# A change to a kernel

A Trainium2 kernel in raw Bass. Each change is traced through the code before it is run; then its result is given, and at the end why.

## The kernel

This version passes the check below. Parts that the changes do not touch are left out, as marked.

~~~python
from contextlib import ExitStack
import concourse.bass as bass
from concourse import mybir
F32 = mybir.dt.float32
BF16 = mybir.dt.bfloat16
I32 = mybir.dt.int32
ALU = mybir.AluOpType
ACT = mybir.ActivationFunctionType
AX = mybir.AxisListType
P = 128
EPS = 1e-5
NEG_BIG = -1.0e38
# ... lines 13 to 15 left out
STEPS = 8
TILES = STEPS * SUB
# ... lines 18 to 26 left out
class Shapes:
    def __init__(self, x, src, gat_W, w1, w2):
        self.N, self.D = x.shape
        self.E = src.shape[0]
        self.H = gat_W.shape[1]
# ... lines 32 to 46 left out
        self.BATCH = -(-(self.BLOCKS + self.NT) // STEPS)
        self.SG = -(-(self.BATCH * STEPS + STEPS) // P)
# ... lines 49 to 55 left out
class Core:
    def __init__(self, nc, ctx):
        self.nc, self.ctx = nc, ctx
        self.used = []
    def sem(self, name):
        self.used.append(self.nc.alloc_semaphore(name))
        return self.used[-1]
# ... lines 63 to 66 left out
    def sems(self, name, n):
        return [self.sem(f"{name}_{j}") for j in range(n)]
    def sb(self, ctx, name, shape, dt=F32):
        return ctx.enter_context(self.nc.sbuf_tensor(name, shape, dt))
    def ps(self, ctx, name, shape, dt=F32):
# ... lines 72 to 75 left out
    def __init__(self, eng, sem, start=0):
        self.eng, self.sem, self.n = eng, sem, start
# ... lines 78 to 85 left out
class RoundTable:
# ... lines 87 to 89 left out
    def fetch(self, i):
# ... lines 91 to 93 left out
        _, values = self.nc.values_load_multi_w_load_instructions(
            self.row[:, bass.ds(start + skip, n)], engines=(self.engine,), min_val=0, max_val=self.top,
# ... lines 96 to 98 left out
def staged(eng, steps, stages, depth, tables=()):
    def tick(i, j):
        for s, stage in stages:
            back, slot = (0, j - s) if j >= s else (1, j - s + depth)
            if not isinstance(i, int):
                stage(i - back, slot, i * depth + (j - s), False)
            elif 0 <= i * depth + j - s < steps:
                stage(i - back, slot, i * depth + j - s, i == back)
# ... lines 107 to 109 left out
    rounds = steps // depth
# ... lines 111 to 114 left out
    with eng.Fori(2, rounds) as i:
# ... lines 116 to 118 left out
    if any(lag for lag, _ in stages):
        fetch(rounds)
    for j in range(max(lag for lag, _ in stages)):
        tick(rounds, j)
# ... lines 123 to 126 left out
def setup(k, S, ins, C):
# ... lines 128 to 131 left out
    tr = k.sem("wfb_transposed")
    with ExitStack() as ctx:
# ... lines 134 to 141 left out
        def row(v):
            return v.rearrange("(a d) -> a d", a=1).partition_broadcast(P) if len(v.shape) == 1 else v
        loads = [
            *[(C.waug[:, t, 0:S.W - 1].rearrange("p (h c) -> p h c", c=S.HW)[:, :, 0:S.HD],
               ins["L0_gnn_W"][t * P:(t + 1) * P, :, :]) for t in range(2)],
            (att[:, 0, :], ins["L0_gnn_att_src"].rearrange("h d -> (h d)").partition_broadcast(P)),
            (att[:, 1, :], ins["L0_gnn_att_dst"].rearrange("h d -> (h d)").partition_broadcast(P)),
            (C.gat_bias[:, :], ins["L0_gnn_bias"].partition_broadcast(P)),
            (C.gamma[:, :], ins["L0_ffn_gamma"].partition_broadcast(P)),
            (C.beta[:, :], ins["L0_ffn_beta"].partition_broadcast(P)),
            (C.wr[:, :, :], ins["L0_ffn_Wr"].rearrange("(c p) n -> p c n", p=P)),
            (C.br[:, :], ins["L0_ffn_br"].partition_broadcast(P)),
            (wraw[:, 0, :], ins["L1_gnn_W_f"]),
            (wraw[:, 1, :], ins["L1_gnn_W_b"]),
            (C.gnn_bias[:, :], ins["L1_gnn_bias_param"].partition_broadcast(P)),
            (C.wg[:, :, :], ins["L1_ffn_gate_w"].rearrange("(c p) n -> p c n", p=P)),
            (C.bg[:, :], ins["L1_ffn_gate_b"].partition_broadcast(P)),
# ... lines 159 to 169 left out
        def _(dve):
# ... lines 171 to 176 left out
            c.mark(dve.tensor_copy(C.wiota[:, :], wi[:, :]))
            c.mark(dve.memset(C.ones[:, :], 1.0))
            c.mark(dve.memset(C.eps[:, :], EPS))
            c.mark(dve.memset(C.one[:, :], 1.0))
# ... lines 181 to 189 left out
            dve.wait_ge(tr, 1)
            c.link(dve.tensor_copy(C.wfb[:, :, :], pt[:, :, :].rearrange("p (c a) n -> p c (a n)", c=2)))
        @block.tensor
        def _(pe):
# ... lines 194 to 198 left out
            last.then_inc(tr, 1)
def project_nodes(k, S, C, tag, x_res, rhs, n_out, out_sb, xn_all=None, load_x=None, affine=None, zeroed=(), xn_rows=None):
# ... lines 201 to 214 left out
    with ExitStack() as ctx:
# ... lines 216 to 226 left out
        def tile_of(t, g, j):
            return t[:, bass.ds(g * GROUP + j, 1), :].rearrange("p a d -> p (a d)")
# ... lines 229 to 253 left out
        def _(dve):
            if load_x is not None:
                dve.wait_ge(xl, 1 + 16 * (S.NT // GROUP + 1))
            def group(g, first):
# ... lines 258 to 261 left out
                for j in range(GROUP):
                    dve.wait_ge(ln, at + (j + 1))
                    dve.nop(nofuse=True)
# ... lines 265 to 302 left out
        def _(act):
            def root(g):
# ... lines 305 to 307 left out
                else:
                    act.wait_ge(ln, g * ops + 2 * GROUP)
                    nc.scalar.activation(sd[:, :], mv[:, :, 1], ACT.Sqrt, bias=C.eps[:, 0:1]).then_inc(rt, 1)
# ... lines 311 to 380 left out
def edge_lists(k, S, ins, T):
# ... lines 382 to 391 left out
    with ExitStack() as ctx:
# ... lines 393 to 407 left out
        def cells(first, pitch, parts, groups):
            return bass.AP(tensor=dst.tensor, offset=first, ap=[[pitch, parts], [P * BLK, groups], [1, 1]])
# ... lines 410 to 443 left out
        def _(dve):
            c = Chain(dve, ch)
            def flat(t):
# ... lines 447 to 451 left out
            c.mark(dve.tensor_scalar(flat(hi_i), flat(si), P.bit_length() - 1, None, ALU.arith_shift_right))
            c.mark(dve.tensor_scalar(flat(sf), flat(si), float(S.ROWS - 1), None, ALU.min))
            c.mark(dve.tensor_copy(df[:, :, :], di[:, :, own]))
            dve.wait_ge(ch, 3)
            c.mark(dve.tensor_copy(hi[:, :], flat(hi_i)))
            c.mark(dve.scalar_tensor_tensor(out=lo[:, :], in0=flat(hi_i), scalar=-float(P), in1=flat(si),
                                            op0=ALU.mult, op1=ALU.add))
            c.mark(dve.scalar_tensor_tensor(out=flat(low), in0=flat(hi_i), scalar=-float(P), in1=flat(si),
# ... lines 460 to 462 left out
            dve.tensor_scalar(flat(fs), flat(fs), NEG_BIG, None, ALU.mult)
            c.mark(dve.tensor_scalar(flat(fe), flat(fe), NEG_BIG, None, ALU.mult))
class SourceCount:
    def __init__(self, k, S, C, T, ctx, out):
        self.S, self.C, self.T, self.out = S, C, T, out
# ... lines 468 to 484 left out
    def onehots(self, dve, t):
        if t >= 2:
            dve.wait_ge(self.cu, t - 1)
        at = slice(t * CH, (t + 1) * CH)
        for out, data, w in ((self.ohl, self.lo, P), (self.ohh, self.hi, self.S.NT)):
            shape = [P, CH // 2, w, 2]
            last = dve.tensor_tensor(out[:, t % 2, :, :, :],
                                     data[:, at].rearrange("p (u t) -> p u t", t=2).unsqueeze(2).to_broadcast(shape),
                                     self.io[:, 0:w, :].unsqueeze(1).to_broadcast(shape), ALU.is_equal)
        last.then_inc(self.co, 1)
# ... lines 495 to 503 left out
def edge_tables(k, S, C, ins, T):
    nc = k.nc
    NB, NJ, NQ, SG = S.BLOCKS, S.BATCHES, S.SUPER, S.SG
    GS = P // STEPS
# ... lines 508 to 518 left out
    sg = k.sems("step_rows_gathered", SG)
# ... lines 520 to 525 left out
    rg = k.sems("block_rows_gathered", NJ)
# ... lines 527 to 530 left out
    with ExitStack() as ctx:
        d0 = k.sb(ctx, "block_first", [1, NB], I32)
        d1 = k.sb(ctx, "block_last", [1, NB], I32)
        e0 = k.sb(ctx, "block_first_unit", [1, NB], I32)
        e1 = k.sb(ctx, "block_last_unit", [1, NB], I32)
        gf = k.sb(ctx, "group_first", [1, NB])
        gl_f = k.sb(ctx, "group_last", [1, NB])
        row = k.sb(ctx, "unit_rows", [1, 2, 2, NB])
        un = k.sb(ctx, "unit_counts", [1, NB])
        zero = k.sb(ctx, "unit_zero", [1, NB])
        wide = k.sb(ctx, "unit_rows_wide", [P, 2, 2, NB])
        cmp = k.sb(ctx, "unit_compare", [P, NB])
        junk = k.sb(ctx, "unit_junk", [P, NB])
# ... lines 544 to 548 left out
        sb = k.sb(ctx, "step_block", [P, SG])
# ... lines 550 to 578 left out
        half = -(-NB // 2)
        cuts = [(a, min(a + half, NB)) for a in (0, half)]
# ... lines 581 to 585 left out
        def _(sp):
            ends = dst[0:(NB - 1) * BLK].rearrange("(a b e) -> a b e", a=1, e=BLK)
            last = dst[(NB - 1) * BLK:S.E].rearrange("(a e) -> a e", a=1)
            sp.dma_start(d0[:, 0:NB - 1], ends[:, :, 0], allow_slow_non_contiguous=True).then_inc(ld, 16)
            sp.dma_start(d1[:, 0:NB - 1], ends[:, :, BLK - 1], allow_slow_non_contiguous=True).then_inc(ld, 16)
            sp.dma_start(d0[:, NB - 1:NB], last[:, 0:1]).then_inc(ld, 16)
            sp.dma_start(d1[:, NB - 1:NB], last[:, S.E - (NB - 1) * BLK - 1:]).then_inc(ld, 16)
# ... lines 593 to 597 left out
            for j in range(SG):
                sp.wait_ge(sd, j + 1)
                at = slice(j * P, (j + 1) * P)
                sp.dma_start(T.local[at, :], sl[:, j, :]).then_inc(sv, 16)
# ... lines 602 to 607 left out
                for m in range(GS):
                    for rows, own in ((T.idx, sx), (T.minus, sn)):
                        sp.dma_start(rows[j * GS + m, :, :],
                                     own[:, j, m * STEPS:(m + 1) * STEPS, :].rearrange("p k t -> p (k t)")).then_inc(xs, 16)
# ... lines 612 to 624 left out
        def _(pool):
# ... lines 626 to 629 left out
            for j in range(SG):
                pool.indirect_dma_start(
                    out=sr[:, j, :, :, :].rearrange("p a t e -> p (a t e)"), out_offset=None, in_=T.gat[:, :],
                    in_offset=bass.IndirectOffsetOnAxis(ap=sb_i[:, j:j + 1], axis=0)).then_inc(sg[j], 16)
            pool.wait_ge(bi, 1)
            for j in range(NJ):
                pool.indirect_dma_start(
                    out=vr[:, j, :, :].rearrange("p a e -> p (a e)"), out_offset=None, in_=T.gnn[:, :],
                    in_offset=bass.IndirectOffsetOnAxis(ap=bk_i[:, j:j + 1], axis=0)).then_inc(rg[j], 16)
        @block.vector
        def _(dve):
# ... lines 641 to 646 left out
            c.link(dve.tensor_scalar(rep[:, 1, :], C.wiota[0:UNITS, 0:1].to_broadcast([UNITS, P]), 0.0, None,
# ... lines 648 to 653 left out
            for m, shift in enumerate((P.bit_length() - 1, QUAD.bit_length() - 1)):
# ... lines 655 to 658 left out
                c.link(dve.tensor_tensor(row[:, m, 1, 0:NB - 1], gf[:, 1:NB], gl_f[:, 0:NB - 1], ALU.is_equal))
                c.mark(dve.tensor_scalar(un[:, 0:1], gl_f[:, 0:1], 1.0, None, ALU.add))
                c.link(dve.tensor_tensor(un[:, 1:NB], gl_f[:, 1:NB], gl_f[:, 0:NB - 1], ALU.subtract))
                c.link(dve.tensor_tensor(un[:, 1:NB], un[:, 1:NB], row[:, m, 1, 0:NB - 1], ALU.add))
                c.link(dve.tensor_tensor_scan(row[:, m, 0, :], zero[:, :], un[:, :], 0.0, ALU.add, ALU.add))
                dve.nop(nofuse=True).then_inc(rr, 1)
# ... lines 665 to 669 left out
            def place(m, groups, block_of, shared):
                for j in range(groups):
                    c.link(dve.tensor_scalar(cmp[:, :], wide[:, m, 0, :], kn[:, j:j + 1], 0.0, ALU.is_le, ALU.add,
                                             accum_out=block_of[:, j:j + 1]))
                    c.link(dve.tensor_tensor_reduce(out=junk[:, :], in0=cmp[:, :], in1=wide[:, m, 1, :], scale=1.0,
# ... lines 675 to 683 left out
            dve.nop(nofuse=True).then_inc(bs, 1)
# ... lines 685 to 690 left out
            dve.nop(nofuse=True).then_inc(bi, 1)
            count.table(dve)
            for j in range(SG):
# ... lines 694 to 700 left out
                for t in counted(j):
                    count.onehots(dve, t)
            for j in range(NJ):
                dve.wait_ge(rg[j], 16)
                dve.tensor_scalar(vr[:, j, 0, :], vr[:, j, 0, :], gc[:, j:j + 1], None, ALU.subtract).then_inc(cr, 1)
                for t in counted(SG + j):
                    count.onehots(dve, t)
# ... lines 708 to 765 left out
def gat_edges(k, S, C, T, acc):
    nc = k.nc
    H, HD, HW, W, NT = S.H, S.HD, S.HW, S.W, S.NT
    NB = S.BATCH
    RING = 4
    FEATS = W - 1
    TH = TILES * H
    PIECES = 3
    BANKS = 4
    PART = TILES // 4
    CHAIN = 9
    io = k.sem("gat_iota")
    cn = k.sem("gat_constants_ready")
    wt = k.sem("gat_windows_loaded")
# ... lines 780 to 789 stand in the diff
    vr = k.sem("gat_dst_terms_read")
    us = k.sem("gat_src_terms_packed")
    xt = k.sem("gat_src_terms_turned")
    ct = k.sem("gat_tile_totals_ready")
    cm = k.sem("gat_tile_totals_moved")
    cs = k.sem("gat_tile_carries_ready")
    ce = k.sem("gat_tile_carries_moved")
    mx = k.sem("gat_maxima_ready")
# ... lines 798 to 800 left out
    ms = k.sem("gat_messages_ready")
    rp = k.sem("gat_rescale_ready")
    rs = k.sem("gat_window_rescaled")
    sc = k.sem("gat_step_summed")
    ad = k.sem("gat_step_added")
    ch = k.sem("gat_exponent_chain")
    with ExitStack() as ctx:
        tab = k.sb(ctx, "gat_windows", [1, S.SG * P], I32)
# ... lines 809 to 817 stand in the diff
        tsel = k.sb(ctx, "gat_tile_select", [TH, TILES])
# ... lines 819 to 825 stand in the diff
        pp = k.sb(ctx, "gat_previous", [H, 1])
        car = k.sb(ctx, "gat_carries", [TH, 2])
        junk = k.sb(ctx, "gat_junk", [TH, 2, TILES])
        u = k.sb(ctx, "gat_src_terms", [P, TH])
        v = k.sb(ctx, "gat_dst_terms", [P, TILES, H])
        z = k.sb(ctx, "gat_sums", [P, 2 * TH + H])
        q = k.sb(ctx, "gat_exponents", [P, TH + H])
        f = k.sb(ctx, "gat_factors", [1, 2, H])
        pXM = k.ps(ctx, "gat_turned_ps", [P, 2, P])
        pX, pM = pXM[:, 0, :], pXM[:, 1, :]
        pW = k.ps(ctx, "gat_numerators_ps", [P, TILES, H])
        pV = k.ps(ctx, "gat_dst_terms_ps", [P, TILES, PIECES, H])
# ... lines 838 to 841 left out
        def until(eng, sem, value):
            if not isinstance(value, int) or value > 0:
                eng.wait_ge(sem, value)
        def rounds(eng, slot, tail):
            for n in range(RING):
                slot(n, 0, n)
            with eng.Fori(1, NB // RING) as i:
                for a in range(RING):
                    slot(i * RING + a, i, RING + a)
            for n in range(NB, NB + tail):
                slot(n, n // RING, n)
        def windows(engine, first, n):
            _, values = nc.values_load_multi_w_load_instructions(
                tab[0:1, bass.ds(first, n)], engines=(engine,), min_val=0, max_val=NT - 1,
                skip_runtime_bounds_check_because="the windows were clamped to their range when they were built")
            return values
# ... lines 858 to 865 stand in the diff
                sp.dma_start(idx[:, b, :], T.idx[bass.ds(n, 1), :, :].rearrange("a p t -> p (a t)")).then_inc(li[b], 16)
                if a >= RING:
                    sp.wait_ge(oc, n - (RING - 1))
                    sp.nop(nofuse=True)
                sp.dma_start(tgt[:, b, :], T.minus[bass.ds(n, 1), :, :].rearrange("a p t -> p (a t)")).then_inc(lk[b], 16)
                if a >= RING:
                    sp.wait_ge(mx, n - (RING - 1))
                    sp.nop(nofuse=True)
                rows = T.flags[bass.ds(n * TILES, TILES), :]
# ... lines 875 to 886 stand in the diff
            def slot(n, i, a):
                b = a % RING
                pool.wait_ge(li[b], i * 16 + 16)
                pool.nop(nofuse=True)
                if a >= RING:
                    pool.wait_ge(sc, n * STEPS - STEPS * (RING - 1))
                    pool.nop(nofuse=True)
                for t in range(TILES):
                    pool.indirect_dma_start(
                        out=g[:, b, t, :], out_offset=None, in_=T.h[:, :],
                        in_offset=bass.IndirectOffsetOnAxis(ap=idx[:, b, t:t + 1], axis=0)).then_inc(ga[b], 16)
# ... lines 898 to 904 stand in the diff
                nc.scalar.copy(u[:, :].rearrange("p (t h) -> p t h", h=H),
                               g[:, b, :, 0:FEATS].rearrange("p t (h c) -> p t h c", c=HW)[:, :, :, HD]).then_inc(us, 1)
            def numerators(k, a):
                b = a % RING
                act.wait_ge(eq, k + 1)
                nc.scalar.activation(pW[:, :, :].rearrange("p t h -> p (t h)"), q[:, 0:TH], ACT.Exp)
# ... lines 911 to 923 stand in the diff
                if a >= RING:
                    act.wait_ge(sc, n * STEPS - STEPS * (RING - 1))
                for t in range(TILES):
# ... lines 927 to 943 stand in the diff
            dve.wait_ge(io, 1)
            dve.tensor_copy(run[:, 0, 0:TILES], sel_i[:, :]).then_inc(cn, 1)
            dve.memset(cb[:, :, :, :], NEG_BIG).then_inc(cn, 1)
# ... lines 947 to 965 stand in the diff
                dve.wait_ge(xt, k + 1)
                dve.tensor_tensor_scan(run[:, 0, :], fl[:, b, 0, :], pX, NEG_BIG, ALU.add, ALU.max).then_inc(ch, 1)
                dve.tensor_tensor_scan(run[:, 1, ::-1], fl[:, b, 1, ::-1], pXM[:, 0, ::-1], NEG_BIG, ALU.add, ALU.max).then_inc(ch, 1)
                dve.wait_ge(ch, k * CHAIN + 2)
                dve.tensor_scalar(rhs[:, 0, :], tsel[:, :], run[:, 0, P - 1:P], None, ALU.mult)
                dve.tensor_scalar(rhs[:, 1, :], tsel[:, :], run[:, 1, 0:1], None, ALU.mult).then_inc(ct, 1)
            def carries(k, a):
                b, m = a % RING, a % 2
# ... lines 974 to 984 left out
            def maxima(k, a):
                b = a % RING
                dve.wait_ge(ce, k + 1)
                for n in range(2):
                    dve.tensor_tensor_reduce(out=junk[:, n, :], in0=pH[:, A_CAR + n * TILES:A_CAR + (n + 1) * TILES],
                                             in1=tsel[:, :], scale=1.0, scalar=0.0, op0=ALU.mult, op1=ALU.add,
                                             accum_out=car[:, n:n + 1]).then_inc(ch, 1)
                dve.wait_ge(ch, k * CHAIN + 4)
                dve.tensor_tensor_scan(run[:, 0, :], fl[:, b, 0, :], pX, car[:, 0:1], ALU.add, ALU.max).then_inc(ch, 1)
                dve.wait_ge(ch, k * CHAIN + 5)
                dve.tensor_tensor_scan(run[:, 1, ::-1], fl[:, b, 1, ::-1], run[:, 0, ::-1], car[:, 1:2],
                                       ALU.add, ALU.max).then_inc(mx, 1)
            def exponents(k, a):
                dve.wait_ge(pv, k + 1)
                dve.tensor_reduce(v[:, :, :], pV[:, :, :, :].rearrange("p t s h -> p t h s"), AX.X, ALU.add).then_inc(vr, 1)
# ... lines 1000 to 1008 left out
                until(dve, ex, k)
# ... lines 1010 to 1019 left out
            def window(w):
                return acc[:, bass.ds(w, 1), :].rearrange("p a c -> p (a c)")
            def rescale(j, w):
                dve.wait_ge(rp, j + 1)
                until(dve, ad, j * STEPS)
# ... lines 1025 to 1027 left out
            def add(j, s, w):
                dve.wait_ge(sc, j * STEPS + (s + 1))
                if s:
                    dve.wait_ge(ad, j * STEPS + s)
# ... lines 1032 to 1034 left out
            def slot(n, i, a):
                chain, now, tail = 1 <= a <= NB, 2 <= a <= NB + 1, 3 <= a <= NB + 2
                h = STEPS // 2
                if now and tail:
                    w = windows(mybir.EngineType.DVE, (n - 3) * STEPS + h, STEPS)
                elif now:
                    w = [None] * h + list(windows(mybir.EngineType.DVE, (n - 2) * STEPS, h))
                elif tail:
                    w = windows(mybir.EngineType.DVE, (n - 3) * STEPS + h, h)
# ... lines 1044 to 1063 left out
                        add(n - 2, s, w[h + s])
                if now:
                    messages(n - 2, a - 2, 3)
                if chain:
                    exponents(n - 1, a - 1)
                if now:
                    for s in (2, 3):
                        add(n - 2, s, w[h + s])
# ... lines 1072 to 1080 stand in the diff
                pe.wait_ge(oc, j + 1)
                until(pe, rs, j)
                out = pH[:, A_RES:A_RES + FEATS].rearrange("p (h c) -> p h c", c=HW)
                first = o[0:1, a % RING, 0, :]
                pe.matmul(out, first, f[:, a % 2, :].unsqueeze(2).to_broadcast([1, H, HW]), start=True, stop=False)
                pe.matmul(out, first, minus[:, :].rearrange("p (h c) -> p h c", c=HW), start=False, stop=True).then_inc(rp, 1)
            def turn_terms(k):
                pe.wait_ge(us, k + 1)
                until(pe, mx, k)
                until(pe, eq, k)
# ... lines 1091 to 1095 left out
            def move_carries(k, a):
                pe.wait_ge(cs, k + 1)
                until(pe, eq, k)
                for n in range(2):
                    pe.matmul(pH[:, A_CAR + n * TILES:A_CAR + (n + 1) * TILES], eselT[:, :],
                              cb[:, a % 2, n, n:n + TILES], start=True, stop=True)
                pe.transpose(pH[0:1, A_PREV:A_PREV + H], pp[:, :], C.ident[0:H, 0:H]).then_inc(ce, 1)
            def turn_maxima(k):
                pe.wait_ge(mx, k + 1)
                pe.transpose(pM, run[:, 1, :], C.ident[:, :]).then_inc(mt, 1)
            def scatter(j, a, s):
                b = a % RING
                if s % 2 == 0:
                    pe.wait_ge(ms, j * 4 + (s // 2 + 1))
                if s == 0:
                    pe.wait_ge(oc, j + 1)
                until(pe, ad, j * STEPS + (s + 1 - BANKS))
                for t in range(SUB):
# ... lines 1114 to 1124 stand in the diff
            def slot(n, i, a):
                chain, now, tail = 1 <= a <= NB, 2 <= a <= NB + 1, 3 <= a <= NB + 2
                h = STEPS // 2
                if a < NB:
                    w = windows(mybir.EngineType.PE, n * STEPS, STEPS)
                if now:
                    factors(n - 2, a - 2)
                if chain:
# ... lines 1133 to 1137 left out
                    move_totals(n - 1)
                if now:
                    for s in (0, 1):
                        scatter(n - 2, a - 2, s)
                if chain:
                    move_carries(n - 1, a - 1)
                    turn_maxima(n - 1)
                if now:
# ... lines 1146 to 1152 stand in the diff
            rounds(pe, slot, 3)
def gat_finish(k, S, C, acc, x_res, x_dram):
    nc = k.nc
    NT, H, HD, HW, D = S.NT, S.H, S.HD, S.HW, S.D
    NG = NT // GROUP
    FEATS = S.W - 1
    xm = k.sem("residual_pad_clear")
    xl = k.sems("residual_x_loaded", 2)
# ... lines 1161 to 1167 left out
        last = NG - 1
# ... lines 1169 to 1203 left out
def zero_fill(eng, bufs, zf, sem):
    n = 0
    for buf in bufs:
        flat = buf.rearrange("(p r) d -> p (r d)", p=P)
        for at in range(0, flat.shape[1], ZCOLS):
            w = min(ZCOLS, flat.shape[1] - at)
            eng.dma_start(flat[:, at:at + w], zf[:, 0:w]).then_inc(sem, 16)
            n += 16
    return n
def gnn_split(k, S, C, T, z, x_res, zb3):
# ... lines 1214 to 1221 left out
    zs = k.sems("zf_pieces_stored", 2)
# ... lines 1223 to 1290 left out
def gnn_dense(k, S, C, T, z, x_res, zb3, acc):
    nc = k.nc
    NT, NQ, NC = S.NT, S.SUPER, PAIRS
# ... lines 1294 to 1304 left out
    cl = k.sems("codes_loaded", SLOTS)
# ... lines 1306 to 1315 left out
    zg = k.sems("front_rows_gathered", 2)
    with ExitStack() as ctx:
# ... lines 1318 to 1332 left out
        py = k.ps(ctx, "back_ps", [P, 512])
# ... lines 1334 to 1336 left out
        def until(eng, sem, value):
            if not isinstance(value, int) or value > 0:
                eng.wait_ge(sem, value)
        def supersteps(eng, slot, tail):
            for q in range(BODY):
                slot(q, 0, q)
            with eng.Fori(1, NQ // BODY) as i:
                for a in range(BODY):
                    slot(i * BODY + a, i, BODY + a)
            for q in range(NQ // BODY * BODY, NQ + tail):
                slot(q, q // BODY, q)
# ... lines 1348 to 1351 left out
        def _(sp):
# ... lines 1353 to 1357 left out
            def turn(q):
                sp.wait_ge(ae, NC * (q + 1))
                if q:
                    sp.wait_ge(te, 16 * q)
                if q >= SLOTS:
                    sp.wait_ge(yf, CHUNKS * ((q - SLOTS) // 2 + 1))
                sp.dma_start_transpose(AV[:, q % SLOTS, :].rearrange("p (h n) -> p h n", h=NT),
                                       AT[:, q % 2, :, :].rearrange("p h v -> p (h v)")).then_inc(te, 16)
            for q in range(SLOTS - 1):
                load(q)
            for q in range(NQ):
                if q + SLOTS - 1 < NQ:
                    load(q + SLOTS - 1)
                turn(q)
        @block.gpsimd
        def _(pool):
            pool.iota(i2_i[:, :], pattern=[[1, 2 * P]], base=0, channel_multiplier=0).then_inc(io, 1)
            pool.iota(pat_i[:, :, :], pattern=[[1, NT], [NT, QUAD]], base=0, channel_multiplier=0).then_inc(io, 1)
            for s in range(NQ):
# ... lines 1377 to 1379 left out
                pool.indirect_dma_start(
                    out=zfv[:, s % SLOTS, :], out_offset=None, in_=T.zf3[:, :],
                    in_offset=bass.IndirectOffsetOnAxis(ap=C.vnode[:, s:s + 1], axis=0)).then_inc(zg[r % 2], 16)
        @block.vector
        def _(dve):
# ... lines 1385 to 1392 left out
            def onehots(q, r, k, c):
                n = c // DUO % SLOTS
                if c == 0:
                    dve.wait_ge(cl[k % SLOTS], r * 16 + 16)
                until(dve, bu, q * NC + (c + DUO - DUO * SLOTS))
                at = slice(2 * HITS * c, 2 * HITS * (c + DUO))
                for out, table, w, a in ((ol, io_b, P, 1), (oj, pat, CW, 0)):
                    shape = [P, QUADS, w, HITS]
                    last = dve.tensor_tensor(out[:, n, :, :, :],
                                             ct[:, k % SLOTS, a, at].rearrange("p (u t) -> p u t", t=HITS).unsqueeze(2)
                                             .to_broadcast(shape),
                                             table[:, :, :].unsqueeze(1).to_broadcast(shape), ALU.is_equal)
                last.then_inc(oh, 1)
            def add_front(q, k, c):
# ... lines 1407 to 1410 left out
                until(dve, ya, f - (CHUNKS - 1) if k >= 5 else 0)
                dve.tensor_tensor(yfT[:, at:at + CN], yfT[:, at:at + CN], pf[:, n, 0:CN], ALU.add).then_inc(ya, 1)
            def sum_back(q, k):
                n = (k - 1) % 2
                dve.wait_ge(yb, q)
                until(dve, mg, q - 2)
                dve.tensor_scalar(mrg[:, n, :], i2[:, :], C.vlocal[:, bass.ds(q - 1, 1)], None, ALU.is_equal)
                dve.tensor_reduce(ybv[:, n, :], py[:, 0:3 * P].rearrange("p (s f) -> p f s", s=3), AX.X,
                                  ALU.add).then_inc(yr, 1)
            def add_back(q, k):
                w = dve.value_load(C.swin[0:1, bass.ds(q - 2, 1)], min_val=0, max_val=NT - 1)
                dve.wait_ge(mg, q - 1)
                until(dve, md, q - 2)
                rows = acc[:, bass.ds(w, 2), :].rearrange("p a f -> p (a f)")
# ... lines 1425 to 1432 left out
            def slot(q, r, k):
                for c in range(NC):
                    if k < NQ and c % DUO == 0:
                        onehots(q, r, k, c)
# ... lines 1437 to 1440 left out
            supersteps(dve, slot, 4)
        @block.scalar
        def _(act):
            act.wait_ge(io, 7)
            def slot(q, r, k):
# ... lines 1446 to 1453 left out
            supersteps(act, slot, 0)
        @block.tensor
        def _(pe):
            pe.wait_ge(io, 7)
            def build(q, k, c):
# ... lines 1459 to 1461 left out
                until(pe, ae, q * NC + (c - 1))
# ... lines 1463 to 1467 left out
            def back(q, k, g):
                if g == 0:
                    pe.wait_ge(ae, q * NC)
                    until(pe, yr, q - 1)
# ... lines 1472 to 1477 left out
            def merge(q, k):
                pe.wait_ge(yr, q - 1)
                until(pe, md, q - 2)
# ... lines 1481 to 1484 left out
            def front(q, r, k, c):
# ... lines 1486 to 1490 left out
                until(pe, ya, q * HALF + ((c - 1) // 2 - 3 * HALF - 1))
# ... lines 1492 to 1497 left out
            def slot(q, r, k):
# ... lines 1499 to 1507 left out
            supersteps(pe, slot, 3)
def gnn_finish(k, S, C, T, z, acc, x_res):
# ... lines 1510 to 1513 left out
    xl = k.sems("residual_loaded", NT // GROUP)
# ... lines 1515 to 1561 left out
def route(k, S, C, tag, tok, logits, bias, choices, n_exp, capacity, src_of, dst_of, weight, gtab):
    nc = k.nc
    NT, X = S.NT, n_exp
# ... lines 1565 to 1574 left out
    RING = 4
    with ExitStack() as ctx:
        lg = k.sb(ctx, f"{tag}_logits", [P, NT, X])
        t0 = k.sb(ctx, f"{tag}_t0", [P, NT, X])
        pv = k.sb(ctx, f"{tag}_pv", [P, NT, X])
# ... lines 1580 to 1602 left out
        ot = k.sb(ctx, f"{tag}_onehot_tile", [P, RING, tiles])
# ... lines 1604 to 1616 left out
        def _(dve):
            c = Chain(dve, ch)
            tt, ts = dve.tensor_tensor, dve.tensor_scalar
            c.link(tt(lg[:, :, :], logits[:, :, :], over(bias[:, :]), ALU.add))
            c.link(dve.memset(zero[:, :], 0.0))
            c.link(ts(valid[:, :], C.wiota[:, :], float(S.N) - 0.5, None, ALU.is_lt))
# ... lines 1623 to 1629 left out
            if choices == 2:
                first_of(lg, mx[:, 0, :], mk[:, 0, :, :])
                c.link(dve.tensor_copy(pv[:, :, :], lg[:, :, :]))
                c.link(ts(t0[:, :, :], mk[:, 0, :, :], 2.0 * NEG_BIG, None, ALU.mult))
                c.link(tt(pv[:, :, :], pv[:, :, :], t0[:, :, :], ALU.add))
                c.link(dve.tensor_reduce(mx[:, 1, :], pv[:, :, :], AX.X, ALU.max))
                first_of(pv, mx[:, 1, :], mk[:, 1, :, :])
                c.link(tt(dd[:, :], mx[:, 1, :], mx[:, 0, :], ALU.subtract))
                dve.nop(nofuse=True).then_inc(ex, 1)
# ... lines 1639 to 1643 left out
            else:
                c.link(tt(pv[:, :, :], lg[:, :, :], wide(mx[:, 0, :]), ALU.subtract))
                dve.nop(nofuse=True).then_inc(ex, 1)
# ... lines 1647 to 1649 left out
                c.link(tt(pv[:, :, :], pos[:, :, :], wide(dd[:, :]), ALU.mult))
                c.link(dve.tensor_reduce(mx[:, 0, :], pv[:, :, :], AX.X, ALU.max))
                first_of(pv, mx[:, 0, :], mk[:, 0, :, :])
# ... lines 1653 to 1655 left out
            dve.nop(nofuse=True).then_inc(mr, 1)
# ... lines 1657 to 1677 left out
            for n in range(choices):
# ... lines 1679 to 1698 left out
                c.link(ts(own[:, n, :], C.wiota[:, :], float(n * S.ROWS + 1), None, ALU.add))
            for m in range(choices * NT):
# ... lines 1701 to 1704 left out
                ts(ot[:, m % RING, :], C.iota[:, 0:tiles], hi[:, n, i:i + 1], own[:, n, i:i + 1],
# ... lines 1706 to 1709 left out
            c.link(ts(spare[:, :], C.iota[:, 0:tiles], float(P), C.wiota[:, 0:1], ALU.mult, ALU.add))
# ... lines 1711 to 1718 left out
        def _(act):
# ... lines 1720 to 1722 left out
            else:
                nc.scalar.activation(pos[:, :, :], pv[:, :, :], ACT.Exp).then_inc(eo, 1)
        @block.tensor
        def _(pe):
            pe.wait_ge(mr, 1)
            flat = both[:, :, :].rearrange("p n x -> p (n x)")
            pe.matmul(pk[:, 0:NT * X], C.upper[:, :], flat, start=True, stop=True)
            pe.matmul(pt[:, 0:NT * X], C.ones[:, :], flat, start=True, stop=True).then_inc(rk, 1)
            for m in range(choices * NT):
                pe.wait_ge(oh, m + 1)
                pe.matmul(pi[:, :], ol[:, m % RING, :], ot[:, m % RING, :], start=m == 0,
                          stop=m == choices * NT - 1).then_inc(ou, 1)
def experts(k, S, C, tag, tok, groups, F, func, xn, y, src_of, dst_of, w1, b1, w2, b2, expert_of):
# ... lines 1736 to 1739 left out
    wl = k.sems(f"{tag}_weights_loaded", 2)
    xl = k.sems(f"{tag}_rows_loaded", 2)
# ... lines 1742 to 1747 left out
    ys = k.sems(f"{tag}_out_stored", 2)
    with ExitStack() as ctx:
# ... lines 1750 to 1759 left out
        py = k.ps(ctx, f"{tag}_out_ps", [P, 2, 512])
        block = ctx.enter_context(nc.Block())
        @block.sync
        def _(sp):
            def load(i, b, t, first):
                e = expert_of(sp, t)
                if not first:
                    sp.wait_ge(yc, (t - 1) * Q)
                    sp.nop(nofuse=True)
                sp.dma_start(w1s[:, b, :, :], w1[bass.ds(e, 1), :, :].rearrange("a (c p) f -> p (a c) f", p=P)).then_inc(wl[b], 16)
                sp.dma_start(b1s[:, b, :], b1[bass.ds(e, 1), :].rearrange("a (p c) -> p (a c)", p=P)).then_inc(wl[b], 16)
                sp.dma_start(w2s[:, b, :, :], w2[bass.ds(e, 1), :, :].rearrange("a (p c) d -> p (a c) d", p=P)).then_inc(wl[b], 16)
                sp.dma_start(b2s[:, b, :], b2[bass.ds(e, 1), :].rearrange("a d -> (a d)").partition_broadcast(P)).then_inc(wl[b], 16)
            staged(sp, groups, [(0, load)], 2)
        @block.gpsimd
        def _(pool):
            def take(t):
                if t >= 2:
                    pool.wait_ge(tp, 2 * (t - 1))
                for q in range(Q):
                    pool.indirect_dma_start(
                        out=xr[:, t % 2, q, :], out_offset=None, in_=xn[:, :],
                        in_offset=bass.IndirectOffsetOnAxis(ap=src_of[:, t * Q + q:t * Q + q + 1], axis=0)).then_inc(xl[t % 2], 16)
            def put(t):
                pool.wait_ge(yc, (t + 1) * Q)
                for q in range(Q):
                    pool.indirect_dma_start(
                        out=y[:, :], out_offset=bass.IndirectOffsetOnAxis(ap=dst_of[:, t * Q + q:t * Q + q + 1], axis=0),
# ... lines 1788 to 1796 left out
        def _(pe):
            def turn(i, b, t, first):
                pe.wait_ge(xl[b], i * (16 * Q) + 16 * Q)
                if not (first and b == 0):
                    pe.wait_ge(tc, t * 2)
                for c in range(2):
                    for q in range(Q):
                        last = pe.transpose(px[:, c, q * P:(q + 1) * P], xr[:, b, q, c * P:(c + 1) * P], C.ident[:, :])
                    last.then_inc(tp, 1)
# ... lines 1806 to 1824 left out
            staged(pe, groups, [(1, hidden), (0, turn), (1, outs)], 2)
        @block.scalar
        def _(act):
            def hidden(i, b, t, first):
                for f in range(FC):
# ... lines 1830 to 1832 left out
                    nc.scalar.activation(hT[:, f, :], ph[:, f % 2, 0:tok], func, bias=b1s[:, b, f:f + 1]).then_inc(hc, 1)
# ... lines 1834 to 1849 left out
def combine(k, S, tag, choices, weight, rows, x_res, guard, out):
# ... lines 1851 to 1853 left out
    gt = k.sems(f"{tag}_rows_taken", parts)
# ... lines 1855 to 1858 left out
    with ExitStack() as ctx:
# ... lines 1860 to 1894 left out
        def _(act):
            for g in range(parts):
                act.wait_ge(gt[g], 16 * choices)
                for n in range(choices):
                    for i in range(g * GROUP, (g + 1) * GROUP):
                        last = nc.scalar.activation(y[:, n, i, :], y[:, n, i, :], ACT.Copy, scale=weight[:, n, i:i + 1])
# ... lines 1901 to 1925 left out
def gnn_moe_kernel(nc, ins, out):
    S = Shapes(ins["x"], ins["src"], ins["L0_gnn_W"], ins["L0_ffn_W1"], ins["L1_ffn_w1"])
    NT, D, H = S.NT, S.D, S.H
    with ExitStack() as top:
        k = Core(nc, top)
        C, T = Namespace(), Namespace()
        C.ident = k.sb(top, "ident", [P, P])
        C.ones = k.sb(top, "ones", [P, P])
        C.iota = k.sb(top, "iota", [P, P])
        C.upper = k.sb(top, "upper", [P, P])
        C.lower = k.sb(top, "lower", [P, P])
        C.wiota = k.sb(top, "wiota", [P, NT])
        C.eps = k.sb(top, "eps", [P, 1])
        C.one = k.sb(top, "one", [P, 1])
        C.waug = k.sb(top, "w_aug", [P, 2, D + 2 * H])
        C.wfb = k.sb(top, "w_fb", [P, 2, D])
        C.wr = k.sb(top, "w_router", [P, 2, S.NX1])
        C.wg = k.sb(top, "w_gate", [P, 2, S.NX2])
        C.br = k.sb(top, "b_router", [P, S.NX1])
        C.bg = k.sb(top, "b_gate", [P, S.NX2])
        C.gat_bias = k.sb(top, "gat_bias", [P, D])
        C.gnn_bias = k.sb(top, "gnn_bias", [P, D])
        C.gamma = k.sb(top, "gamma", [P, D])
        C.beta = k.sb(top, "beta", [P, D])
        C.in_deg = k.sb(top, "in_deg", [P, NT])
        C.out_deg = k.sb(top, "out_deg", [P, NT])
        C.dinv = k.sb(top, "inv_root_degrees", [P, 2, NT])
        C.vnode = k.sb(top, "vrow_nodes", [P, S.SUPER], I32)
        C.vlocal = k.sb(top, "vrow_local", [P, S.SUPER])
        C.swin = k.sb(top, "super_window", [1, S.SUPER], I32)
        T.h = k.dram("h_rows", [NT * P, S.W])
        T.x = k.dram("residual_rows", [NT * P, D])
        T.zf3 = k.dram("zf_piece_rows", [NT * P, 3 * P], BF16)
        T.gnn = k.dram("gnn_block_rows", [S.BG * P, 2 * BLK])
        T.gat = k.dram("gat_block_rows", [S.BG * P, 4 * BLK])
        T.idx = k.dram("gat_batch_sources", [S.SG * P // STEPS, P, TILES], I32)
        T.minus = k.dram("gat_batch_minus_targets", [S.SG * P // STEPS, P, TILES])
        T.local = k.dram("gat_step_targets", [S.SG * P, BLK], BF16)
        T.flags = k.dram("gat_tile_flags", [S.SG * P * SUB, 2 * P])
        T.least = k.dram("gat_tile_least", [2, S.SG * P * SUB])
        T.window = k.dram("gat_step_windows", [S.SG * P], I32)
        T.hi = k.dram("source_his", [P, S.BG * BLK], BF16)
        T.lo = k.dram("source_los", [P, S.BG * BLK], BF16)
        T.group = k.dram("unit_groups", [S.BATCHES * P])
        T.codes = k.dram("unit_codes", [S.BATCHES * P // UNITS, P, 4 * UNITS], BF16)
        T.xn = k.dram("normal_rows", [S.ROWS, D])
        T.y1 = k.dram("moe1_rows_out", [2 * S.ROWS + S.G1 * TOK1, D])
        T.y2 = k.dram("moe2_rows_out", [S.ROWS + S.G2 * TOK2, D])
# ... lines 1974 to 1990 left out
        def moe(tag, tok, rhs, bias, choices, X, capacity, affine, groups, F, func, y, w, guard, store):
            with ExitStack() as ctx:
# ... lines 1993 to 1996 left out
                with ExitStack() as inner:
# ... lines 1998 to 2000 left out
                    route(k, S, C, tag, tok, logits, bias, choices, X, capacity, src_of, dst_of, weight, gtab)
                per = groups // X
                if capacity is None:
                    def expert_of(eng, t):
                        return eng.value_load(gtab[0:1, bass.ds(t, 1)], min_val=0, max_val=X - 1)
# ... lines 2006 to 2022 left out
        moe("moe2", TOK2, C.wg, C.bg, 1, S.NX2, S.CAP, None, S.G2, S.F2, ACT.Relu, T.y2,
# ... lines 2024 to 2043 left out
~~~

## The check

Each version is built for the chip and then run in the instruction-level simulator with its race detector on. The run must end, and the outputs must be finite and agree with the reference within bounds. A version can fail by a data race, a semaphore race, a deadlock, NaN or inf, wrong values, a read of memory that it has not written, or a refusal by the build. The simulator fills memory that was never written with NaN and refuses most reads of bytes that still belong to an earlier tile. The race detector takes semaphore waits and drains, with what follows from them, as order. Queue order serves between TensorE's matmuls and transposes, except in the row-tile case below; on another engine it does not order a compute instruction's write after an earlier compute instruction's read, whatever the distance. It also counts as data races, when nothing orders them, two engines on one PSUM bank and 32-partition quadrant, reads included; two matmuls from different row tiles of one tiling mode into one bank and quadrant; and two Pool instructions in which different Q7 cores both read or both write the same 16 partitions, the cores being counted from each operand's start partition. A wait on an engine's compute instruction covers its earlier compute instructions. Most reads of SBUF or PSUM bytes last written under another tensor's name are refused, padding included.

## Change 1, to the kernel above

~~~diff
--- before.py
+++ after.py
@@ -780,10 +780,9 @@
     li = k.sems("gat_sources_loaded", RING)
     lk = k.sems("gat_minus_targets_loaded", RING)
     lg = k.sems("gat_flags_loaded", RING)
-    lt = k.sems("gat_targets_loaded", 2)
     ga = k.sems("gat_rows_gathered", RING)
-    ot = k.sem("gat_onehot_T_ready")
-    ab = k.sem("gat_distances_ready")
+    ot = k.sem("gat_onehot_bf_ready")
+    tr = k.sem("gat_onehot_turned")
     od = k.sem("gat_onehot_distances_ready")
     oc = k.sem("gat_onehot_ready")
     pv = k.sem("gat_dst_terms_ready")
@@ -809,9 +808,9 @@
         idx = k.sb(ctx, "gat_sources", [P, RING, TILES], I32)
         fl = k.sb(ctx, "gat_flags", [TH, RING, 2, P])
         lst = k.sb(ctx, "gat_least", [H, RING, 2, TILES])
-        loc = k.sb(ctx, "gat_targets", [P, 2, TILES * P], BF16)
+        ob = k.sb(ctx, "gat_onehot_bf", [P, TILES, P], BF16)
         g = k.sb(ctx, "gat_rows", [P, RING, TILES, W])
-        oT = k.sb(ctx, "gat_onehot_T", [P, TILES, P], BF16)
+        oT = k.sb(ctx, "gat_onehot_T", [P, 2, TILES, P], BF16)
         o = k.sb(ctx, "gat_onehot", [P, RING, TILES, P])
         tgt = k.sb(ctx, "gat_minus_targets", [P, RING, TILES])
         sel_i = k.sb(ctx, "gat_select_int", [P, TILES], I32)
@@ -819,7 +818,6 @@
         esel = k.sb(ctx, "gat_head_select", [TH, H])
         eselT = k.sb(ctx, "gat_head_select_T", [H, TH])
         minus = k.sb(ctx, "gat_minus_one", [1, FEATS])
-        nodes = k.sb(ctx, "gat_minus_node", [P, 1])
         run = k.sb(ctx, "gat_running", [TH, 2, P])
         rhs = k.sb(ctx, "gat_tile_totals", [TH, 2, TILES])
         cb = k.sb(ctx, "gat_tile_carries", [H, 2, 2, TILES + 1])
@@ -858,8 +856,17 @@
         @block.sync
         def _(sp):
             sp.dma_start(tab[:, :], T.window.rearrange("(b k) -> b k", b=1)).then_inc(wt, 16)
+            def turn(n, a):
+                sp.wait_ge(ot, n + 1)
+                sp.nop(nofuse=True)
+                until(sp, pv, n - 1)
+                sp.nop(nofuse=True)
+                sp.dma_start_transpose(oT[:, a % 2, :, :], ob[:, :, :].rearrange("p t n -> p (t n)")).then_inc(tr, 16)
             def slot(n, i, a):
                 b = a % RING
+                if a >= NB:
+                    turn(n - 1, a - 1)
+                    return
                 if a >= RING:
                     sp.wait_ge(ga[b], i * (16 * TILES))
                     sp.nop(nofuse=True)
@@ -875,12 +882,10 @@
                 sp.dma_start(fl[:, b, :, :].rearrange("p a e -> p (a e)"), rows.unsqueeze(1).to_broadcast([TILES, H, 2 * P]))\
                   .then_inc(lg[b], 16)
                 sp.dma_start(lst[:, b, :, :], T.least[:, bass.ds(n * TILES, TILES)].partition_broadcast(H)).then_inc(lg[b], 16)
-                if a >= 2:
-                    sp.wait_ge(ot, n - 1)
+                if a >= 1:
+                    turn(n - 1, a - 1)
                     sp.nop(nofuse=True)
-                sp.dma_start(loc[:, b % 2, :], T.local[bass.ds(n * STEPS, STEPS), :].rearrange("k e -> (k e)").partition_broadcast(P))\
-                  .then_inc(lt[b % 2], 16)
-            rounds(sp, slot, 0)
+            rounds(sp, slot, 1)
         @block.gpsimd
         def _(pool):
             pool.iota(sel_i[:, :], pattern=[[H, TILES]], base=0, channel_multiplier=-1).then_inc(io, 1)
@@ -898,7 +903,7 @@
             rounds(pool, slot, 0)
         @block.scalar
         def _(act):
-            act.wait_ge(cn, 7)
+            act.wait_ge(cn, 6)
             def src_terms(k, i, a):
                 b = a % RING
                 act.wait_ge(ga[b], i * (16 * TILES) + 16 * TILES)
@@ -911,13 +916,6 @@
                 nc.scalar.activation(g[:, b, :, 0:FEATS].rearrange("p t (h c) -> p t h c", c=HW)[:, :, :, HD],
                                      q[:, 0:TH].rearrange("p (t h) -> p t h", h=H), ACT.Exp)
                 nc.scalar.activation(f[:, a % 2, :], q[0:1, TH:TH + H], ACT.Exp).then_inc(ex, 1)
-            def turned_onehots(n, i, a):
-                act.wait_ge(lt[a % 2], (i * 2 + a % RING // 2) * 16 + 16)
-                until(act, pv, n)
-                flat = oT[:, :, :].rearrange("p t e -> p (t e)")
-                nc.scalar.activation(loc[:, a % 2, :], loc[:, a % 2, :], ACT.Abs, bias=nodes[:, 0:1]).then_inc(ab, 1)
-                act.wait_ge(ab, n + 1)
-                nc.scalar.activation(flat, loc[:, a % 2, :], ACT.Relu, bias=C.one[:, 0:1], scale=-1.0).then_inc(ot, 1)
             def onehots(n, i, a):
                 b = a % RING
                 act.wait_ge(lk[b], i * 16 + 16)
@@ -927,17 +925,20 @@
                     last = nc.scalar.activation(o[:, b, t, :], C.iota[:, :], ACT.Abs, bias=tgt[:, b, t:t + 1])
                 last.then_inc(od, 1)
                 act.wait_ge(od, n + 1)
+                until(act, tr, n * 16)
                 flat = o[:, b, :, :].rearrange("p t e -> p (t e)")
+                nc.scalar.activation(ob[:, :, :].rearrange("p t n -> p (t n)"), flat, ACT.Relu, bias=C.one[:, 0:1],
+                                     scale=-1.0).then_inc(ot, 1)
                 nc.scalar.activation(flat, flat, ACT.Relu, bias=C.one[:, 0:1], scale=-1.0).then_inc(oc, 1)
             def slot(n, i, a):
                 if 1 <= a <= NB:
                     src_terms(n - 1, i - (1 if a % RING == 0 else 0), a - 1)
-                if a < NB:
-                    turned_onehots(n, i, a)
+                if a == 0:
+                    onehots(0, 0, 0)
+                if a + 1 < NB:
+                    onehots(n + 1, i + (1 if a % RING == RING - 1 else 0), a + 1)
                 if 1 <= a <= NB:
                     numerators(n - 1, a - 1)
-                if a < NB:
-                    onehots(n, i, a)
             rounds(act, slot, 1)
         @block.vector
         def _(dve):
@@ -947,19 +948,18 @@
             dve.memset(z[:, :], 0.0).then_inc(cn, 1)
             dve.memset(q[:, :], 0.0).then_inc(cn, 1)
             dve.memset(minus[:, :], -1.0).then_inc(cn, 1)
-            dve.tensor_scalar(nodes[:, :], C.wiota[:, 0:1], -1.0, None, ALU.mult).then_inc(cn, 1)
             dve.memset(acc[:, :, :], 0.0).then_inc(cn, 1)
-            dve.wait_ge(cn, 7)
+            dve.wait_ge(cn, 6)
             dve.tensor_scalar(tsel[:, :], run[:, 0, 0:TILES], 0.0, None, ALU.is_le).then_inc(cn, 1)
             dve.tensor_scalar(run[:, 1, 0:TILES], run[:, 0, 0:TILES], -float(H), None, ALU.is_gt).then_inc(cn, 1)
+            dve.wait_ge(cn, 8)
+            dve.tensor_tensor(tsel[:, :], tsel[:, :], run[:, 1, 0:TILES], ALU.mult).then_inc(cn, 1)
             dve.wait_ge(cn, 9)
-            dve.tensor_tensor(tsel[:, :], tsel[:, :], run[:, 1, 0:TILES], ALU.mult).then_inc(cn, 1)
-            dve.wait_ge(cn, 10)
             dve.tensor_reduce(esel[:, :], C.ident[:, :].rearrange("p (t h) -> p h t", h=H), AX.X, ALU.add).then_inc(cn, 1)
             dve.wait_ge(wt, 16)
+            dve.wait_ge(cn, 11)
+            dve.tensor_copy(eselT[:, :], pXM[0:H, 0, :]).then_inc(cn, 1)
             dve.wait_ge(cn, 12)
-            dve.tensor_copy(eselT[:, :], pXM[0:H, 0, :]).then_inc(cn, 1)
-            dve.wait_ge(cn, 13)
             def totals(k, i, a):
                 b = a % RING
                 dve.wait_ge(lg[b], i * 32 + 32)
@@ -1072,9 +1072,9 @@
             rounds(dve, slot, 3)
         @block.tensor
         def _(pe):
-            pe.wait_ge(cn, 11)
+            pe.wait_ge(cn, 10)
             pe.transpose(pXM[0:H, 0, :], esel[:, :], C.ident[:, :]).then_inc(cn, 1)
-            pe.wait_ge(cn, 13)
+            pe.wait_ge(cn, 12)
             pe.wait_ge(wt, 16)
             def factors(j, a):
                 pe.wait_ge(ex, j + 1)
@@ -1114,11 +1114,11 @@
                     last = pe.matmul(po[:, s % BANKS, 0:W], o[:, b, s * SUB + t, :], g[:, b, s * SUB + t, :],
                                      start=t == 0, stop=t == SUB - 1)
                 last.then_inc(sc, 1)
-            def dst_terms(n, w):
-                pe.wait_ge(ot, n + 1)
+            def dst_terms(n, a, w):
+                pe.wait_ge(tr, n * 16 + 16)
                 until(pe, vr, n)
                 for t in range(TILES):
-                    last = pe.matmul(pV[:, t, :, :].rearrange("p s h -> p (s h)"), oT[:, t, :],
+                    last = pe.matmul(pV[:, t, :, :].rearrange("p s h -> p (s h)"), oT[:, a % 2, t, :],
                                      C.adst[:, bass.ds(w[t // SUB], 1), :].rearrange("p a h -> p (a h)"),
                                      start=True, stop=True)
                 last.then_inc(pv, 1)
@@ -1146,7 +1146,7 @@
                     for s in (2, 3):
                         scatter(n - 2, a - 2, s)
                 if a < NB:
-                    dst_terms(n, w)
+                    dst_terms(n, a, w)
                 if now:
                     for s in (h, h + 1):
                         scatter(n - 2, a - 2, s)
~~~

### Trace

1. The hunks, in order.
- Semaphores: `lt` and `ab` go. `ot` is renamed and `tr` is added.
- Buffers: `loc` goes, and `ob` [P, TILES, P] BF16 comes. `oT` gains a dimension of 2.
- `nodes` goes.
- SP: a new `turn` transposes `ob` into `oT[:, a % 2]` and increments `tr` by 16. Slot `a >= NB` only turns, and the tail becomes 1.
- SP: the `loc` load and its wait on `ot` are replaced by `turn(n - 1, a - 1)`.
- ACT: the first wait on `cn` becomes 6.
- ACT: `turned_onehots` goes.
- ACT: `onehots` waits on `tr`, writes `ob` (inc `ot`), then rewrites `o[:, b]` (inc `oc`). It now runs one batch ahead.
- DVE and PE: the `cn` constants are renumbered.
- PE: `dst_terms` waits on `tr` and reads `oT[:, a % 2]`.

2. `cn` count. One increment leaves with `nodes`, so the first group ends at 6. `tsel` gives 7 and `run[:, 1]` gives 8. The product waits for 8 and gives 9, and `esel` waits for 9 and gives 10. PE waits for 10 and gives 11, and the copy to `eselT` waits for 11 and gives 12. PE and DVE then wait for 12. The chain is consistent, and ACT's 6 is the old 7 less one.

3. Orientation. `ob` holds [edge, tile, node]. A transpose of each 128x128 block gives [node, tile, edge], which is what `oT[:, t, :]` must be as the stationary operand. The data is 2-byte, the partitions are 128, the destination is SBUF and the issuer is SP, which the Trainium skill's DMA page asks of a transpose. The only transposing stream printed here is SP. Who writes `ob` before its first read? ACT in `onehots(0)`, and `turn(0)` waits for `ot` 1. This closes.

4. Slots of `oT`. `turn(n)` writes `oT[n % 2]`, last read by `dst_terms(n - 2)`. The line `until(sp, pv, n - 1)` gives pv >= n - 1, which is the completion of `dst_terms(n - 2)`. For n = 0 and 1 there is no earlier reader. For n = 6 the slot is 0 and pv >= 5 covers `dst_terms(4)`. RING is 4, so the parity of `a` is that of `n` in the loop. This holds.

5. The single `ob`. Can ACT overwrite it while SP's DMA reads it? `until(act, tr, n * 16)` asks for turns 0 to n - 1 in full. Could two DMAs share `tr` in flight? `turn(n)` needs ot >= n + 1, and that increment comes after ACT saw tr >= 16n, so at most one is in flight. PE's `tr` wait of 16n + 16 is therefore a full completion.

6. ACT instructions inside `onehots`. For n = 0, the Abs activations write `o[:, 0, t, :]` and the last gives od = 1. ACT waits `od >= 1`, so the reads after it are safe. Then come two neighbours:
`nc.scalar.activation(ob[...], flat, ACT.Relu, ...).then_inc(ot, 1)` reads all of `flat`, which is `o[:, 0]`.
`nc.scalar.activation(flat, flat, ACT.Relu, ...).then_inc(oc, 1)` writes all of the same `flat`.
Is anything between them? No wait and no drain stands there. The increment of `ot` is on the first, but ACT does not wait for `ot`; only SP does. The check states that on an engine other than TensorE, queue order does not order a write after an earlier read, whatever the distance. The `od` wait precedes both and covers only the Abs writes. The pair is an unordered read and write of the same bytes, for every n from 0 on.

7. Could some path through another engine order that pair? The `tr` wait for this batch comes in `onehots(n + 1)`, after the second activation was issued. Nothing withholds the second activation until the first has completed. The removed code had a wait on `ab` between its two activations; it guarded a read after a write, and left with its block. Each Relu alone is in place or out of place with legal operands, so the fault is in the pair only.

8. Steady-state waits. ACT slot m runs `onehots(m + 1)`, which wants sc >= 8(m + 1) - 24, so `scatter(m - 3)`. That needs `numerators(m - 3)` from ACT slot m - 2. It also wants `turn(m)`, which wants `onehots(m)` from slot m - 1 and `dst_terms(m - 2)`. SP slot m + 1 wants `maxima(m - 3)`. None points forward to ACT slot m. Start: `onehots(0)`, then `onehots(1)` waits tr >= 16, given by SP slot 1 after its loads. No cycle in the middle.

9. The last loop trip. In `rounds`, the loop passes `RING + a`, so the last slot has a = 7 and n = NB - 1. The guard `if a + 1 < NB` is a Python test of 8 < NB, true for any NB above 8. It emits `onehots(NB, NB // RING, 8)`, which waits `lk[0] >= (NB // 4) * 16 + 16`. SP loads `lk[0]` only NB/4 times, since slot NB does nothing but `turn` and return, so the count stops at (NB // 4) * 16. ACT would then hang before `numerators(NB - 1)`. The value of NB rests on sizes not printed; with NB = 8 exactly the guard would be false and no extra call appears.

10. The batch index. At a = 3, `onehots(4, 1, 4)` waits `lk[0] >= 32`, which is the second load of slot 0. This is right for all but the overrun in step 9.

11. Weighing. Two faults stand. The read of `flat` for `ob` against the in-place write of `flat` occurs in the very first batch, on every schedule, under the ordering rule of the check. The overrun of the one-ahead `onehots` would hang only at the end of the loop, and depends on NB being above 8. The first is met earlier and needs no size. The forecast is a data race on `gat_onehot` between two ScalarE activations.

Verdict before the run: it fails with a data race (chance of passing: 3 in 100).

### Result

The version deadlocked.

~~~text
DeadlockException: Deadlock detected!
simulate(): machine quiescent with 9 timeline(s) still parked — deadlock:
  The program has branches, so an instruction said to be still to come may never run.
  Core 0: ACT is stuck at I-18200 (FusedRegOps, just before kernel.py:925): gat_minus_targets_loaded_0 (Sem118) is 416 and must be >= 432. Everything found on this core that adds to it has run; SP I-4098 (DMACopy, kernel.py:877) is the last in program order.
  Core 0: PE is stuck at I-7316 (EventSemaphore, just before kernel.py:1085): gat_numerators_ready (Sem145) is 102 and must be >= 103. ACT I-4844 (Activation, kernel.py:918) adds 1 on each pass of its loop, and ACT is stuck in that loop at I-18200; 4 more instructions would add to it.
  Core 0: SP is stuck at I-7414 (EventSemaphore, just before kernel.py:1181): barrier_Pool_Activation_PE_DVE_SP_release (Sem97) is 0 and must be >= 1. PL I-7417 (EventSemaphore, just before kernel.py:1171) would add 4, but comes 1 instruction after I-7416, where PL is stuck; 15 more instructions would add to it.
  Core 0: PL is stuck at I-7416 (EventSemaphore, just before kernel.py:1171): barrier_Pool_Activation_PE_DVE_SP_gather (Sem96) is 1 and must be >= 4. PE I-7409 (Drain, just after kerne
~~~

## Trying a fix

Step 9: 416 = 26·16 on `gat_minus_targets_loaded_0`, 432 = 27·16, so NB is 104 and ACT sits in `onehots(104)`. PE's missing 103 is `numerators(102)`, not NB - 1. Peeling ACT's last trip makes the guard exact; step 6's unordered pair also needs a wait.

~~~diff
--- before.py
+++ after.py
@@ -841,11 +841,11 @@
             if not isinstance(value, int) or value > 0:
                 eng.wait_ge(sem, value)
-        def rounds(eng, slot, tail):
+        def rounds(eng, slot, tail, peel=0):
             for n in range(RING):
                 slot(n, 0, n)
-            with eng.Fori(1, NB // RING) as i:
+            with eng.Fori(1, NB // RING - peel) as i:
                 for a in range(RING):
                     slot(i * RING + a, i, RING + a)
-            for n in range(NB, NB + tail):
+            for n in range(NB - peel * RING, NB + tail):
                 slot(n, n // RING, n)
         def windows(engine, first, n):
@@ -930,4 +930,5 @@
                 nc.scalar.activation(ob[:, :, :].rearrange("p t n -> p (t n)"), flat, ACT.Relu, bias=C.one[:, 0:1],
                                      scale=-1.0).then_inc(ot, 1)
+                act.wait_ge(ot, n + 1)
                 nc.scalar.activation(flat, flat, ACT.Relu, bias=C.one[:, 0:1], scale=-1.0).then_inc(oc, 1)
             def slot(n, i, a):
@@ -940,5 +941,5 @@
                 if 1 <= a <= NB:
                     numerators(n - 1, a - 1)
-            rounds(act, slot, 1)
+            rounds(act, slot, 1, 1)
         @block.vector
         def _(dve):
~~~

ACT's slots 100 to 103 now get integer `a`, so `a + 1 < NB` drops the call at 103 and keeps its lead elsewhere; `i`, parity and slot agree with `n`. The wait on `ot` orders the in-place Relu after the read and needs nothing from another engine. No buffer grows. What remains is a wrong value or a race hidden by the early stop, in the transposed one-hot or in left-out lines. Chance of passing: 80 in 100.

The patched version passed the check.

The run confirms that the patch cures the deadlock: peeling ACT's last trip removes the overrun and keeps the one-batch lead, at the cost of four unrolled ACT slots. It was not run on a chip. By the check's ordering rule step 6's pair needs a wait, and the one on `ot` gives it; no run tested that wait alone. "now get integer `a`" misleads: `RING + a` was an integer too; now `a` is the batch number.

## Why change 1 failed

The deciding rule comes from the code: a Python guard on `a` cannot see the runtime batch number, and no increment answers the wait for a batch that SP never loads. Before the change the guard was `a < NB` and the call `onehots(n, i, a)`, so the loop named only loaded batches. A chip would hang as well (not run); the Trainium skill's page "Debugging Trainium Hangs" names unsatisfiable semaphore waits as a cause.

The trace in hindsight. Step 9 found the real cause, and step 11 ranked it second as depending on an unprinted size. The forecast went to step 6, the read of `flat` into `ob` followed by the in-place write of `flat`. The failing run got through more than a hundred batches with that pair, and its message names a deadlock, not a race. The patched version orders the pair, so its pass does not show whether the check would have reported it.

Step 9 already had the code that decides: `slot(i * RING + a, i, RING + a)` against `if a + 1 < NB`, and the `return` in SP's slot. Escape needed NB of 8 or less, at most one loop trip, in a kernel built round a runtime loop.

Step 9 also misnamed the batch: slot NB - 1 hangs before `numerators(NB - 2)`.

To carry over. When a stage in a runtime loop is moved ahead, run the last loop trip with the Python-time argument its guard really receives, and check that the producer supplies the batch which the runtime index names.
